# A change to a kernel

A Trainium2 kernel in raw Bass. Each change is traced through the code before it is run; then its result is given, and at the end why.

## The inputs

The reference program's inputs, by name, type and shape:

~~~text
x: float32 [16, 64, 256]
ctx_2048: float32 [16, 64, 256]
g_xattn: float32 [1]
g_ffn: float32 [1]
L0_xattn_gamma: float32 []
L0_ffn_w_gate: float32 [1024, 256]
L0_ffn_w_up: float32 [1024, 256]
L0_ffn_w_down: float32 [256, 1024]
L0_ffn_ln_weight: float32 [1024]
~~~

## The kernel

This version passes the check below. Parts that the changes do not touch are left out, as marked.

~~~python
import concourse.bass as bass
from concourse import mybir
from contextlib import ExitStack
F32 = mybir.dt.float32
BF16 = mybir.dt.bfloat16
ALU = mybir.AluOpType
ACT = mybir.ActivationFunctionType
AX = mybir.AxisListType
P = 128
UNITS, ROWS, COLS = 16, 64, 256
HEADS, DH = 8, 8
INNER = 1024
TILES = UNITS * ROWS // P
KC = COLS // P
IC = INNER // P
BUFS = 4
LN_EPS, CLIP_EPS, RMS_EPS = 1e-5, 1e-5, 1e-6
QMAX = 127.0
ROUND = 1.5 * 2.0 ** 23
SHIFT_ROW = 96
TWO_ONES = 1.0 + 0x3F80 / 2.0 ** 23
LEAD = 5
ITERS = UNITS // BUFS
DMA = 16
FREE = 2
FREE1 = 1
def high_half(ap):
    return ap.bitcast(BF16).rearrange("p (n two) -> p n two", two=2)[:, :, 1]
def build(nc, xh_d, kh_d, vt_d, xtok_d, gx_d, gf_d, gamma_d, wg_d, wu_d, wd_d, lnw_d, scr_q, scr_k, scr_o, scr_i, out_d):
    ctx = ExitStack()
    with ctx:
        def sb(name, shape, dt):
            return ctx.enter_context(nc.sbuf_tensor(name, shape, dt))
        def ps(name, shape, dt):
            return ctx.enter_context(nc.psum_tensor(name, shape, dt))
        def sem(name):
            return ctx.enter_context(nc.semaphore(name))
        FREE_N = HEADS * COLS
        HALF = FREE_N // 2
# ... lines 40 to 48 left out
        vt = sb("vt", [P, KC, UNITS * ROWS], F32)
        vw = sb("vw", [P, 2, KC, HEADS, 32], F32)
        pr = sb("pr", [P, 8, KC, COLS], F32)
        mx = sb("mx", [P, 2, 2 * HEADS], F32)
        mp = sb("mp", [2 * HEADS, 2, P], BF16)
        osb = sb("osb", [P, 2, COLS], F32)
# ... lines 55 to 65 left out
        ones = sb("ones", [P, P], F32)
        gates = sb("gates", [P, 3], F32)
        tg = sb("tg", [P, 2], F32)
        cx = sb("cx", [P, 1], F32)
        x1 = sb("x1", [P, TILES, COLS], F32)
        wf = sb("wf", [P, 3, 2 * INNER], F32)
        wt = sb("wt", [P, 3, 2 * INNER], BF16)
# ... lines 73 to 75 left out
        wsum = sb("wsum", [P, 3], F32)
        wmean = sb("wmean", [P, 3], F32)
        winv = sb("winv", [P, 3], F32)
        lnw = sb("lnw", [P, INNER], F32)
        cd = sb("cd", [P, 1], F32)
# ... lines 81 to 103 left out
        s2 = [ps(f"s2_{n}", [P, 2, 512], F32) for n in range(2)]
        mb = [ps(f"mb_{n}", [P, 512], F32) for n in range(2)]
        mtb = ps("mtb", [P, 512], F32)
        ob = ps("ob", [P, 2, COLS], F32)
        xtp = mb[0][:, 0:128].bitcast(BF16).rearrange("p (c n) -> p c n", c=KC)
        op_ = mb[1][:, 0:COLS]
        htp = mtb[:, :].bitcast(BF16).rearrange("p (c n) -> p c n", c=IC)
        xh_in = [sem(f"xh_in{n}") for n in range(2)]
        kh_in = [sem(f"kh_in{n}") for n in range(2)]
        vt_in = sem("vt_in"); gate_in = sem("gate_in")
        xtok_in = sem("xtok_in"); lnw_in = sem("lnw_in")
        w_in = [sem(f"w_in{n}") for n in range(3)]
        pool_step = sem("pool_step"); q_clear = sem("q_clear"); k_clear = sem("k_clear")
# ... lines 117 to 123 left out
        stack_in = [sem(f"stack_in{n}") for n in range(BUFS)]
        shift_in = [sem(f"shift_in{n}") for n in range(BUFS)]
        max_scored = sem("max_scored"); max_taken = sem("max_taken")
        max_turned = sem("max_turned"); max_cast = sem("max_cast"); max_cut = sem("max_cut")
        scored = sem("scored"); exp_done = sem("exp_done"); v_filled = sem("v_filled")
        pv_done = sem("pv_done"); o_copied = sem("o_copied")
        sums_out = sem("sums_out"); osb_free = sem("osb_free")
        shipped = [sem(f"shipped{n}") for n in range(2)]
        den_inv = sem("den_inv"); den_gated = sem("den_gated")
        inv_out = [sem(f"inv_out{n}") for n in range(2)]; inv_in = [sem(f"inv_in{n}") for n in range(2)]
        att_done = sem("att_done"); finished = sem("finished")
        tanhed = sem("tanhed"); gated = sem("gated")
        w_abs = sem("w_abs"); w_summed = sem("w_summed"); w_stat = sem("w_stat"); w_step = sem("w_step")
        w_ready = sem("w_ready")
# ... lines 138 to 146 left out
        passed = [sem(f"passed{n}") for n in range(4)]
        block = ctx.enter_context(nc.Block())
        STACK0 = [2 * DMA] * BUFS
        SHIFT = 2 * DMA
        STACK = 3 * DMA
        @block.sync
        def _(sp):
            for par in range(2):
                sp.sem_inc(o_out[par], DMA)
            for h in range(2):
                half = slice(h * HALF, (h + 1) * HALF)
                sp.dma_start(qf[:, half], xh_d[:, half]).then_inc(xh_in[h], DMA)
                sp.dma_start(kf[:, half], kh_d[:, half]).then_inc(kh_in[h], DMA)
            for n, g in enumerate((gx_d, gf_d, gamma_d)):
                sp.dma_start(gates[:, n:n + 1], g.rearrange("(a n) -> a n", a=1).to_broadcast((P, 1))).then_inc(gate_in, DMA)
            sp.dma_start(vt[:, :, :], vt_d.rearrange("(c p) n -> p c n", p=P)).then_inc(vt_in, DMA)
            sp.dma_start(wf[:, 0, :].rearrange("p (c n) -> p c n", c=KC), wg_d.rearrange("(c p) n -> p c n", p=P)).then_inc(w_in[0], DMA)
            sp.dma_start(wf[:, 1, :].rearrange("p (c n) -> p c n", c=KC), wu_d.rearrange("(c p) n -> p c n", p=P)).then_inc(w_in[1], DMA)
            sp.dma_start(wf[:, 2, :].rearrange("p (c n) -> p c n", c=IC), wd_d.rearrange("(c p) n -> p c n", p=P)).then_inc(w_in[2], DMA)
            def part_to_dram(scr, at, src, n, h):
                half = slice(h * HALF, (h + 1) * HALF)
                sp.dma_start(scr[:, at, :, half], src[:, n, half]).then_inc(parts_out[h], DMA)
            def parts_to_dram(h):
                for n, done in enumerate((k1_cast, k2_cast, k3_done)):
                    sp.wait_ge(done, h + 1)
                    part_to_dram(scr_k, n, kp, n, h)
                    if n < 2:
                        part_to_dram(scr_k, n + 3, kp, n, h)
                for n, done in enumerate((q1_cast, q2_cast, q3_done)):
                    sp.wait_ge(done, h + 1)
                    part_to_dram(scr_q, n, qp, n, h)
            def load_stack(unit, k, lo, n_cols, arrived):
                src = scr_q[bass.ds(unit, 1), :, :, lo:lo + n_cols].rearrange("o n d c -> (o n d) c")
                sp.dma_start(qs[0:9 * DH, k, lo:lo + n_cols],
                             bass.AP(src.tensor, src.offset, [[0, 3], [FREE_N, 3 * DH], [1, n_cols]])).then_inc(arrived, DMA)
                src = scr_k[bass.ds(unit, 1), :, :, lo:lo + n_cols].rearrange("o n d c -> (o n d) c")
                sp.dma_start(ks[0:9 * DH, k, lo:lo + n_cols],
                             bass.AP(src.tensor, src.offset, [[DH * FREE_N, 3], [FREE_N, 3 * DH], [1, n_cols]])).then_inc(arrived, DMA)
            parts_to_dram(0)
            sp.wait_ge(q_clear, 1)
            sp.wait_ge(k_clear, 1)
            sp.wait_ge(parts_out[0], 8 * DMA)
            load_stack(0, 0, 0, HALF, first_in)
            parts_to_dram(1)
            sp.wait_ge(parts_out[1], 8 * DMA)
            load_stack(0, 0, HALF, HALF, stack_in[0])
            for unit in range(1, BUFS):
                load_stack(unit, unit, 0, FREE_N, stack_in[unit])
            def next_stack(i, k):
                sp.wait_ge(scored, i * 16 + 4 * (k + 1))
                sp.sem_inc(passed[3], 1)
                sp.dma_start(qs[SHIFT_ROW:SHIFT_ROW + 2, k, :], zrow[:, :]).then_inc(stack_in[k], DMA)
                load_stack(i * BUFS + (k + BUFS), k, 0, FREE_N, stack_in[k])
            def shift_rows(i, k):
                buf = k % BUFS
                sp.wait_ge(max_cut, i * BUFS + (k + 1))
                for n in range(2):
                    row = qs[SHIFT_ROW + n:SHIFT_ROW + n + 1, buf, :].rearrange("o (h q) -> o h q", q=P)
                    sp.dma_start(row, mp[:, n, :]).then_inc(shift_in[buf], DMA)
            shift_rows(0, 0)
            shift_rows(0, 1)
            sp.dma_start(x1[:, :, :], xtok_d.rearrange("(t p) n -> p t n", p=P)).then_inc(xtok_in, DMA)
            sp.dma_start(lnw[:, :], lnw_d.rearrange("(a n) -> a n", a=1).to_broadcast((P, INNER))).then_inc(lnw_in, DMA)
            def inv_to_dram(i, m):
                sp.wait_ge(den_gated, i * 2 + (m + 1))
                sp.sem_inc(passed[3], 1)
                sp.dma_start(scr_i[bass.ds(i * 2 + m, 1)].rearrange("o p n -> (o p) n"),
                             inv[:, bass.ds(i * 2 + m, 1), :].rearrange("p o n -> p (o n)")).then_inc(inv_out[m % 2], DMA)
            def inv_by_token(i, m):
                par = m % 2
                sp.wait_ge(att_done, i * 2 + (m - 1 + FREE))
                sp.sem_inc(passed[3], 1)
                sp.wait_ge(inv_out[par], i * DMA + (m // 2 + 1) * DMA)
                sp.sem_inc(passed[3], 1)
                src = scr_i[bass.ds(i * 2 + m, 1)].rearrange("o p n -> (o p) n")
                src = bass.AP(src.tensor, src.offset, [[COLS, 2 * HEADS], [0, DH], [1, COLS]])
                sp.dma_start(invt[:, par, :], src).then_inc(inv_in[par], DMA)
            def turn(i, k, first, last):
                if not last:
                    next_stack(i, k)
                if k == 0 and not first:
                    inv_by_token(i, -2)
                if not last or k + 2 < BUFS:
                    shift_rows(i, k + 2)
                if k == 1 and not first:
                    inv_to_dram(i, -1)
                if k == 2 and not first:
                    inv_by_token(i, -1)
                if k == 3:
                    inv_to_dram(i, 0)
            for k in range(BUFS):
                turn(0, k, True, False)
            with sp.Fori(1, ITERS - 1) as i:
                for k in range(BUFS):
                    turn(i, k, False, False)
            for k in range(BUFS):
                turn(ITERS - 1, k, False, True)
            inv_by_token(ITERS - 1, 0)
            inv_to_dram(ITERS - 1, 1)
            inv_by_token(ITERS - 1, 1)
            out_v = out_d.rearrange("(t p) n -> t p n", p=P)
            with sp.Fori(0, TILES // 2) as i:
                for par in range(2):
                    sp.wait_ge(o_ready, i * 2 + (par + 1 + FREE1))
                    sp.sem_inc(passed[3], 1)
                    sp.dma_start(out_v[bass.ds(i * 2 + par, 1)].rearrange("o p n -> (o p) n"), ot[:, par, :]).then_inc(o_out[par], DMA)
            for par in range(2):
                sp.wait_ge(o_out[par], (TILES // 2 + 1) * DMA)
        @block.gpsimd
        def _(pool):
            pool.sem_inc(att_done, FREE)
            steps = [0]
            def step(ins):
                steps[0] += 1
                ins.then_inc(pool_step, 1)
                pool.wait_ge(pool_step, steps[0])
            step(nc.gpsimd.memset(mhalf[:, :], -0.5))
            nc.gpsimd.memset(ks[64:P, :, :].bitcast(F32), 0.0).then_inc(k_clear, 1)
            pool.wait_ge(k_clear, 1)
            for h in range(2):
                pool.wait_ge(var_eps, h + 1)
                nc.gpsimd.tensor_tensor(rs[:, 4 * h:4 * h + 4], ve[:, 4 * h:4 * h + 4], mhalf[:, 0:4], ALU.pow).then_inc(rstd, 1)
                half = slice(h * HALF, (h + 1) * HALF)
                pool.wait_ge(rk_done, h + 1)
                nc.gpsimd.tensor_tensor(kp[:, 2, half], rk[:, half], high_half(rk[:, half]), ALU.subtract).then_inc(k3_done, 1)
            step(nc.gpsimd.memset(zrow[:, :].bitcast(F32), 0.0))
            nc.gpsimd.memset(ks[SHIFT_ROW:SHIFT_ROW + 2, :, :].bitcast(F32), TWO_ONES).then_inc(consts, 1)
            pool.wait_ge(consts, 1)
            step(nc.gpsimd.memset(ones[:, :], 1.0))
# ... lines 276 to 280 left out
            for buf in range(2):
                for a in range(2):
                    step(nc.gpsimd.memset(vw[:, buf, :, 4 * a:4 * a + 4, 16 * a + 8:16 * a + 16], 1.0))
            pool.wait_ge(vt_in, DMA)
            def fill_values(unit, buf):
                for c in range(KC):
                    for a in range(2):
                        dst = vw[:, buf, c, 4 * a:4 * a + 4, 16 * a:16 * a + 8]
                        src = vt[:, c, bass.ds(unit * ROWS, ROWS)].rearrange("p (g a d) -> p g a d", a=2, d=DH)[:, :, a, :]
                        nc.gpsimd.tensor_copy(dst, src).then_inc(v_filled, 1)
            for unit in range(2):
                fill_values(unit, unit)
            for n in range(3):
                w, wr = wf[:, n, :], wt[:, n, :]
                pool.wait_ge(w_stat, 3)
                nc.gpsimd.tensor_scalar(w, w, winv[:, n:n + 1], ROUND, ALU.mult, ALU.add).then_inc(w_step, 1)
                pool.wait_ge(w_step, 2 * n + 1)
                nc.gpsimd.tensor_scalar(w, w, -ROUND, 1.0, ALU.add, ALU.mult).then_inc(w_step, 1)
                pool.wait_ge(w_step, 2 * n + 2)
                nc.gpsimd.tensor_scalar(wr, w, 1.0, -1.0, ALU.min, ALU.max).then_inc(w_ready, 1)
            def ship(i, k):
                r, tile, unit = k % 2, i * 2 + k // 2, i * BUFS + k
                pool.wait_ge(o_copied, i * BUFS + (k + 1 + 1))
                pool.sem_inc(passed[0], 1)
                pool.dma_start(scr_o[bass.ds(unit, 1)].rearrange("o p n -> (o p) n"), osb[:, r, :]).then_inc(sums_out, DMA)
                pool.wait_ge(sums_out, i * BUFS * DMA + (k + 1) * DMA)
                pool.sem_inc(osb_free, 1)
                base = scr_o[bass.ds(unit, 1)].rearrange("o p n -> (o p) n")
                pool.dma_start(num[ROWS * r:ROWS * (r + 1), bass.ds(tile, 1), :].rearrange("p o n -> p (o n)"),
                               bass.AP(base.tensor, base.offset, [[2 * DH * COLS, HEADS], [COLS, DH], [1, COLS]])).then_inc(shipped[r], DMA)
                base = scr_o[bass.ds(unit, 1), DH:DH + 1].rearrange("o p n -> (o p) n")
                pool.dma_start(den[ROWS * r:ROWS * (r + 1), bass.ds(tile, 1), :].rearrange("p o n -> p (o n)"),
                               bass.AP(base.tensor, base.offset, [[2 * DH * COLS, HEADS], [COLS // DH, DH], [1, COLS // DH]])).then_inc(shipped[r], DMA)
            def refill(i, k):
                pool.wait_ge(pv_done, i * 8 + (2 * (k + 2) + FREE))
                fill_values(i * BUFS + (k + 3), (k + 3) % 2)
            def add_attention(i, m):
                tile, par = i * 2 + m, m % 2
                att = num[:, bass.ds(tile, 1), :].rearrange("p o n -> p (o n)")
                xin = x1[:, bass.ds(tile, 1), :].rearrange("p o n -> p (o n)")
                pool.wait_ge(inv_in[par], i * DMA + (m // 2 + 1) * DMA)
                pool.sem_inc(passed[0], 1)
                nc.gpsimd.tensor_tensor(att, att, invt[:, par, :], ALU.mult).then_inc(att_done, 1)
                pool.wait_ge(att_done, i * 2 + (m + 1 + FREE))
                pool.sem_inc(passed[0], 1)
                nc.gpsimd.tensor_tensor(xin, xin, att, ALU.add).then_inc(finished, 1)
            def turn(i, k, first, last):
                ship(i, k)
                if not last or k + 3 < BUFS:
                    refill(i, k)
                if k % 2 == 0 and not first:
                    add_attention(i, k // 2 - 2)
            pool.wait_ge(xtok_in, DMA)
            pool.wait_ge(pv_done, 2 + FREE)
            fill_values(2, 0)
            for k in range(BUFS):
                turn(0, k, True, False)
            with pool.Fori(1, ITERS - 1) as i:
                for k in range(BUFS):
                    turn(i, k, False, False)
            for k in range(BUFS):
                turn(ITERS - 1, k, False, True)
            def rstd_x(n, t0, count):
                pool.wait_ge(a_var, n + 1)
                nc.gpsimd.tensor_tensor(rs2[:, t0:t0 + count], ve2[:, t0:t0 + count], mhalf[:, 0:count], ALU.pow).then_inc(a_rstd, 1)
            def rstd_h(t, par):
                pool.wait_ge(b_var, t + 1)
                nc.gpsimd.tensor_tensor(rh[:, par:par + 1], vh[:, par:par + 1], mhalf[:, 0:1], ALU.pow).then_inc(b_rstd, 1)
            def weigh(t, par, first):
                pool.wait_ge(z_done, t * 2 + 2)
                if not first:
                    pool.wait_ge(y_max, t - 1)
                nc.gpsimd.tensor_tensor(y[:, par, :], z[:, par, :, :].rearrange("p a n -> p (a n)"), lnw[:, :], ALU.mult).then_inc(y_done, 1)
            def scale_y(t, par, first):
                pool.wait_ge(y_scale, t + 1)
                if not first:
                    pool.wait_ge(y_int, t)
                pool.sem_inc(passed[0], 1)
                nc.gpsimd.tensor_scalar(yr, y[:, par, :], sh[:, par:par + 1], ROUND, ALU.mult, ALU.add).then_inc(y_scaled, 1)
                pool.wait_ge(y_scaled, t + 1)
            def period(t, m, lo, hi):
                par = m % 2
                if m - 1 >= lo and m - 1 < hi:
                    rstd_h(t + (m - 1), 1 - par)
                if m < hi:
                    weigh(t + m, par, lo == 0 and m < 2)
                if m - 1 >= lo and m - 1 < hi:
                    scale_y(t + (m - 1), 1 - par, lo == 0 and m - 1 < 1)
# ... lines 369 to 378 left out
                    period(i * 2, m, -9, 99)
            period(0, TILES, 0, TILES)
        @block.scalar
        def _(act):
            act.sem_inc(exp_done, FREE)
            act.sem_inc(osb_free, FREE)
            act.sem_inc(o_copied, 1)
            def cast(dst, n, src, h, ready, at, done):
                half = slice(h * HALF, (h + 1) * HALF)
                act.wait_ge(ready, at)
                nc.scalar.activation(dst[:, n, half], high_half(src[:, half]), ACT.Copy).then_inc(done, 1)
            cast(kp, 0, kf, 0, kh_in[0], DMA, k1_cast)
            cast(kp, 0, kf, 1, kh_in[1], DMA, k1_cast)
            for h in range(2):
                cast(kp, 1, rk, h, rk_done, h + 1, k2_cast)
                cast(qp, 0, qf, h, normed, 4 * (h + 1), q1_cast)
                cast(qp, 1, rq, h, rq_done, h + 1, q2_cast)
            act.wait_ge(gate_in, 3 * DMA)
            nc.scalar.activation(tg[:, :], gates[:, 0:2], ACT.Tanh).then_inc(tanhed, 1)
            def exps(i, b):
                act.wait_ge(pv_done, i * 8 + (b + 1))
                for pair in range(2):
                    act.wait_ge(scored, i * 16 + (2 * b + pair + 1))
                    slot = 4 * (b % 2) + 2 * pair
                    nc.scalar.activation(pr[:, slot:slot + 2, :, :].rearrange("p h c n -> p h (c n)"), s2[pair][:, :, :],
                                         ACT.Exp, scale=float(DH) ** -0.5).then_inc(exp_done, 1)
            def copy_sums(i, k):
                r = k % 2
                act.wait_ge(osb_free, i * BUFS + (k + 1))
                act.wait_ge(pv_done, i * 8 + (2 * k + 2 + FREE))
                nc.scalar.activation(osb[:, r, :], ob[:, r, :], ACT.Copy).then_inc(o_copied, 1)
            def cast_maxima(i, k):
                first = isinstance(i, int) and i == 0 and k == 0
                act.wait_ge(max_turned, i * BUFS + (k + 1))
                if not first:
                    act.wait_ge(shift_in[(k - 1) % BUFS], i * SHIFT + ((k - 1) // BUFS + 1) * SHIFT)
                nc.scalar.activation(mp[:, 0, :], mtb[0:2 * HEADS, 0:P], ACT.Copy).then_inc(max_cast, 1)
            cast_maxima(0, 0)
            cast_maxima(0, 1)
# ... lines 418 to 435 left out
            def copy_xt(t, first):
                act.wait_ge(x_turned, t + 1)
                if not first:
                    act.wait_ge(gu_done, t * 2)
                nc.scalar.activation(xt[:, :, :], xtp, ACT.Copy).then_inc(x_copied, 1)
            def silu(t, first):
                for h in range(2):
                    act.wait_ge(gu_done, t * 2 + (h + 1))
                    if not first:
                        act.wait_ge(z_done, t * 2 + (h - 1))
                    act.sem_inc(passed[1], 1)
                    nc.scalar.activation(sg[:, h, :], s2[h][:, 0, :], ACT.Silu,
                                         scale=gsc[:, bass.ds(t, 1)]).then_inc(silued, 1)
            def square(t, par, first):
                act.wait_ge(z_done, t * 2 + 2)
                if not first:
                    act.wait_ge(squared, t)
                    act.wait_ge(b_var, t - 1)
                nc.scalar.activation(sq[:, :], z[:, par, :, :].rearrange("p a n -> p (a n)"), ACT.Square,
                                     accum_out=ss[:, par:par + 1]).then_inc(squared, 1)
            def to_int(t):
                act.wait_ge(y_scaled, t + 1)
                act.wait_ge(h_turned, t + FREE1)
                nc.scalar.activation(yi[:, :], yr, ACT.Copy, bias=-ROUND).then_inc(y_int, 1)
            def period(t, m, lo, hi):
                par = m % 2
                if m - 2 >= lo and m - 2 < hi:
                    to_int(t + (m - 2))
                if m < hi:
                    square(t + m, par, lo == 0 and m < 2)
                if m + 2 < hi:
                    copy_xt(t + (m + 2), False)
                if m + 1 < hi:
                    silu(t + (m + 1), False)
# ... lines 470 to 482 left out
        def _(dve):
# ... lines 484 to 486 left out
            for h in range(2):
# ... lines 488 to 500 left out
                for j in heads:
                    cols = qf[:, j * COLS:(j + 1) * COLS]
                    nc.vector.tensor_scalar(cols, cols, mv[:, j, 0:1], rs[:, j:j + 1], ALU.subtract, ALU.mult).then_inc(normed, 1)
                dve.wait_ge(normed, 4 * h + 4)
                nc.vector.tensor_tensor(rq[:, half], qf[:, half], high_half(qf[:, half]), ALU.subtract).then_inc(rq_done, 1)
                dve.wait_ge(rq_done, h + 1)
                nc.vector.tensor_tensor(qp[:, 2, half], rq[:, half], high_half(rq[:, half]), ALU.subtract).then_inc(q3_done, 1)
            dve.wait_ge(tanhed, 1)
            nc.vector.tensor_scalar(cx[:, :], tg[:, 0:1], gates[:, 2:3], None, ALU.mult).then_inc(gated, 1)
            def maxima(i, b, cut=None):
                unit, a = b // 2, b % 2
                if a == 0 and not (isinstance(i, int) and i == 0 and b < 4):
                    dve.wait_ge(max_turned, i * 4 + (unit - 1))
                for h in range(4):
                    dve.wait_ge(max_scored, i * 32 + (4 * b + h + 1))
                    j = 4 * a + h
                    nc.vector.tensor_reduce(mx[:, unit % 2, 2 * j:2 * j + 2], mb[h % 2][:, :].rearrange("p (c n) -> p c n", c=KC),
                                            axis=AX.X, op=ALU.max, negate=True).then_inc(max_taken, 1)
                    if cut is not None and h == 1:
                        cut_maxima(i, cut)
            def cut_maxima(i, k):
                dve.wait_ge(max_cast, i * BUFS + (k + 1))
                nc.vector.tensor_tensor(mp[:, 1, :], mtb[0:2 * HEADS, 0:P], mp[:, 0, :], ALU.subtract).then_inc(max_cut, 1)
            def invert(i, m):
                tile = i * 2 + m
                for r in range(2):
                    dve.wait_ge(shipped[r], i * 4 * DMA + (m + 1) * 2 * DMA)
                d = den[:, bass.ds(tile, 1), :].rearrange("p o n -> p (o n)")
                v = inv[:, bass.ds(tile, 1), :].rearrange("p o n -> p (o n)")
                nc.vector.reciprocal(d, d).then_inc(den_inv, 1)
                dve.wait_ge(den_inv, i * 2 + (m + 1))
                nc.vector.tensor_scalar(v, d, cx[:, 0:1], None, ALU.mult).then_inc(den_gated, 1)
            for b in range(8):
                maxima(0, b, b // 2 - 1 if b in (2, 4, 6) else None)
                if b == LEAD - 1:
                    dve.wait_ge(w_summed, 1)
                    nc.vector.tensor_scalar(wmean[:, :], mtb[:, P:P + 3], 1.0 / (COLS * INNER), CLIP_EPS,
                                            ALU.mult, ALU.max).then_inc(w_stat, 1)
                    dve.wait_ge(w_stat, 1)
                    nc.vector.reciprocal(winv[:, :], wmean[:, :]).then_inc(w_stat, 1)
                    nc.vector.tensor_scalar(cd[:, :], wmean[:, 2:3], tg[:, 1:2], 1.0 / QMAX, ALU.mult, ALU.mult).then_inc(w_stat, 1)
            dve.wait_ge(gated, 1)
            def turn(i, first):
                for b in range(8):
                    maxima(i + 1, b, b // 2 - 1 if b % 2 == 0 else None)
                    if b == 0 and not first:
                        invert(i, -1)
                    if b == 4:
                        invert(i, 0)
            turn(0, True)
            with dve.Fori(1, ITERS - 1) as i:
                turn(i, False)
            cut_maxima(ITERS - 1, BUFS - 1)
            invert(ITERS - 1, -1)
            def quantise_x(n, t0, count):
                tiles, cols = range(t0, t0 + count), slice(t0, t0 + count)
                for t in tiles:
                    dve.wait_ge(finished, t + 1)
                    nc.vector.bn_stats(st2[:, t, :], x1[:, t, :]).then_inc(a_stat, 1)
                for t in tiles:
                    dve.wait_ge(a_stat, t + 1)
                    nc.vector.bn_aggr(mv2[:, t, :], st2[:, t, :]).then_inc(a_mean, 1)
                dve.wait_ge(a_mean, t0 + count)
                nc.vector.tensor_scalar(ve2[:, cols], mv2[:, cols, 1], LN_EPS, None, ALU.add).then_inc(a_var, 1)
                dve.wait_ge(a_rstd, n + 1)
                for t in tiles:
                    nc.vector.tensor_scalar(xn[:, t, :], x1[:, t, :], mv2[:, t, 0:1], rs2[:, t:t + 1],
                                            ALU.subtract, ALU.mult).then_inc(a_normed, 1)
                for t in tiles:
                    dve.wait_ge(a_normed, t + 1)
                    nc.vector.tensor_reduce(am[:, t:t + 1], xn[:, t, :], axis=AX.X, op=ALU.max,
                                            apply_absolute_value=True).then_inc(a_max, 1)
                dve.wait_ge(a_max, t0 + count)
                nc.vector.tensor_scalar(ams[:, cols], am[:, cols], CLIP_EPS, 1.0 / QMAX, ALU.max, ALU.mult).then_inc(a_scale, 1)
                dve.wait_ge(a_scale, 2 * n + 1)
                nc.vector.reciprocal(asc[:, cols], ams[:, cols]).then_inc(a_scale, 1)
                nc.vector.tensor_scalar(usc[:, cols], ams[:, cols], wmean[:, 1:2], None, ALU.mult).then_inc(scales, 1)
                nc.vector.tensor_scalar(gsc[:, cols], ams[:, cols], wmean[:, 0:1], None, ALU.mult).then_inc(scales, 1)
                dve.wait_ge(scales, 3 * n + 1)
                nc.vector.scalar_tensor_tensor(out=us2[:, cols], in0=usc[:, cols], scalar=1.0 / INNER, in1=usc[:, cols],
                                               op0=ALU.mult, op1=ALU.mult).then_inc(scales, 1)
                dve.wait_ge(a_scale, 2 * n + 2)
                for t in tiles:
                    last = nc.vector.tensor_scalar(xn[:, t, :], xn[:, t, :], asc[:, t:t + 1], ROUND, ALU.mult, ALU.add)
                    last.then_inc(a_round, 1)
                for t in tiles:
                    dve.wait_ge(a_round, t + 1)
                    nc.vector.tensor_scalar(xi[:, t, :], xn[:, t, :], -ROUND, None, ALU.add).then_inc(x_int, 1)
            def gate_up(t, par, first):
                for h in range(2):
                    dve.wait_ge(silued, t * 2 + (h + 1))
                    if not first and h == 0:
                        dve.wait_ge(squared, t - 1)
                        dve.wait_ge(y_done, t - 1)
                    nc.vector.tensor_tensor(z[:, par, h, :], s2[h][:, 1, :], sg[:, h, :], ALU.mult).then_inc(z_done, 1)
            def mean_square(t, par):
                dve.wait_ge(squared, t + 1)
                nc.vector.tensor_scalar(vh[:, par:par + 1], ss[:, par:par + 1], us2[:, bass.ds(t, 1)], RMS_EPS,
                                        ALU.mult, ALU.add).then_inc(b_var, 1)
# ... lines 600 to 614 left out
            def copy_ht(t):
                dve.wait_ge(h_turned, t + (1 + FREE1))
                dve.wait_ge(down_done, t + FREE1)
                nc.vector.tensor_copy(ht[:, :, :], htp).then_inc(h_copied, 1)
            def result(t, par, stored):
                dve.wait_ge(down_done, t + (1 + FREE1))
                dve.wait_ge(o_out[par], stored)
                xin = x1[:, bass.ds(t, 1), :].rearrange("p o n -> p (o n)")
                nc.vector.scalar_tensor_tensor(out=ot[:, par, :], in0=op_, scalar=osc[:, par:par + 1], in1=xin,
                                               op0=ALU.mult, op1=ALU.add).then_inc(o_ready, 1)
            def period(t, m, lo, hi, stored):
                par = m % 2
                if m - 1 >= lo and m - 1 < hi:
                    mean_square(t + (m - 1), 1 - par)
                if m < hi:
                    gate_up(t + m, par, lo == 0 and m < 2)
                if m - 2 >= lo and m - 2 < hi:
                    copy_ht(t + (m - 2))
                if m - 2 >= lo and m - 2 < hi:
                    result(t + (m - 2), par, stored)
                if m - 1 >= lo and m - 1 < hi:
                    scale_h(t + (m - 1), 1 - par)
# ... lines 637 to 649 left out
        def _(pe):
# ... lines 651 to 653 left out
            def buf_of(b):
                return b // 2 % BUFS
            def columns(stack, b, j, c):
                return stack[:, buf_of(b), j * COLS + c * P:j * COLS + (c + 1) * P]
            def head(stack, b, j):
                return stack[:, buf_of(b), j * COLS:(j + 1) * COLS]
            def score_for_max(i, b, h):
                start = isinstance(i, int) and i == 0 and b == 0
                j = 4 * (b % 2) + h
                if start and h == 0:
                    pe.wait_ge(first_in, 2 * DMA)
                elif h == 0 and (b % 2 == 0 or isinstance(i, int) and i == 0 and b == 1):
                    pe.wait_ge(stack_in[buf_of(b)], i * STACK + (b // 8 * STACK + STACK0[buf_of(b)]))
                if not (start and h < 2):
                    pe.wait_ge(max_taken, i * 32 + (4 * b + h - 1))
                for c in range(KC):
                    mm = nc.tensor.matmul(mb[h % 2][:, c * COLS:(c + 1) * COLS], columns(qs, b, j, c), head(ks, b, j),
                                          start=True, stop=True)
                mm.then_inc(max_scored, 1)
            def score(i, b, h):
                j = 4 * (b % 2) + h
                pair = h // 2
                if h == 0 and b % 2 == 0:
                    pe.wait_ge(shift_in[buf_of(b)], i * SHIFT + (b // 8 + 1) * SHIFT)
                if h % 2 == 0:
                    pe.wait_ge(exp_done, i * 16 + (2 * b + pair + 1))
                for c in range(KC):
                    mm = nc.tensor.matmul(s2[pair][:, h % 2, c * COLS:(c + 1) * COLS], columns(ks, b, j, c), head(qs, b, j),
                                          start=True, stop=True)
                if h % 2:
                    mm.then_inc(scored, 1)
            def values(i, b):
                unit, a = b // 2, b % 2
                r = unit % 2
                pe.wait_ge(exp_done, i * 16 + (2 * b + 2 + FREE))
                if a == 0:
                    pe.wait_ge(v_filled, i * 16 + 4 * (unit + 1))
                    pe.wait_ge(o_copied, i * 4 + (unit + 1))
                for c in range(KC):
                    for g in range(4):
                        mm = nc.tensor.matmul(ob[32 * g:32 * g + 32, r, :], vw[:, r, c, 4 * a + g, :],
                                              pr[:, 4 * (b % 2) + g, c, :],
                                              start=(a == 0 and c == 0), stop=(a == 1 and c == KC - 1))
                mm.then_inc(pv_done, 1)
            def turn_maxima(i, k):
                if not (isinstance(i, int) and i == 0 and k == 0):
                    pe.wait_ge(max_cut, i * 4 + k)
                pe.wait_ge(max_taken, i * 32 + 8 * (k + 1))
                nc.tensor.transpose(mtb[0:2 * HEADS, 0:P], mx[:, k % 2, :], ident[:, :]).then_inc(max_turned, 1)
            def batch(i, b, more_max, more_scores, turn):
                for h in range(4):
                    if more_max:
                        score_for_max(i, b + LEAD, h)
                    if more_scores:
                        score(i, b + 1, h)
                values(i, b)
                if turn:
                    turn_maxima(i, b // 2 + 2)
            pe.wait_ge(consts, 3)
            pe.wait_ge(q_clear, 1)
            pe.wait_ge(k_clear, 1)
            for b in range(LEAD):
                for h in range(4):
                    score_for_max(0, b, h)
                if b % 2:
                    turn_maxima(0, b // 2)
            pe.wait_ge(max_cut, 2)
            pe.wait_ge(w_abs, 3)
            nc.tensor.matmul(mtb[:, P:P + 3], ones[:, :], wsum[:, :], start=True, stop=True).then_inc(w_summed, 1)
            for h in range(4):
                score(0, 0, h)
            with pe.Fori(0, ITERS - 1) as i:
                for b in range(8):
                    batch(i, b, True, True, b % 2 == 0)
            for b in range(8):
                batch(ITERS - 1, b, b + LEAD < 8, b < 7, b % 2 == 0 and b // 2 + 2 < BUFS)
            def turn_x(t, first):
                pe.wait_ge(x_int, t + 1)
                if not first:
                    pe.wait_ge(x_copied, t)
                for c in range(KC):
                    mm = nc.tensor.transpose(xtp[:, c, :], xi[:, t, c * P:(c + 1) * P] if isinstance(t, int)
                                             else xi[:, bass.ds(t, 1), c * P:(c + 1) * P].rearrange("p o n -> p (o n)"), identb[:, :])
                mm.then_inc(x_turned, 1)
            def gate_up(t, first):
                pe.wait_ge(x_copied, t + 1)
                for h in range(2):
                    if not first:
                        pe.wait_ge(z_done, t * 2 + (h - 1))
                    for n, w in enumerate((wgt, wut)):
                        for c in range(KC):
                            mm = nc.tensor.matmul(s2[h][:, n, :], xt[:, c, :], w[:, c, h * 512:(h + 1) * 512],
                                                  start=(c == 0), stop=(c == KC - 1))
                    mm.then_inc(gu_done, 1)
            def turn_h(t):
                pe.wait_ge(y_int, t + 1)
                pe.wait_ge(h_copied, t + FREE1)
                for c in range(IC):
                    mm = nc.tensor.transpose(htp[:, c, :], yi[:, c * P:(c + 1) * P], identb[:, :])
                mm.then_inc(h_turned, 1)
            def down(t):
                pe.wait_ge(h_copied, t + (1 + FREE1))
                pe.wait_ge(o_ready, t + FREE1)
                for c in range(IC):
                    mm = nc.tensor.matmul(op_, ht[:, c, :], wdt[:, c, :], start=(c == 0), stop=(c == IC - 1))
                mm.then_inc(down_done, 1)
            def period(t, m, lo, hi):
                if m - 2 >= lo and m - 2 < hi:
                    turn_h(t + (m - 2))
                if m + 2 < hi:
                    turn_x(t + (m + 2), False)
                if m + 1 < hi:
                    gate_up(t + (m + 1), False)
                if m - 2 >= lo and m - 2 < hi:
                    down(t + (m - 2))
# ... lines 769 to 779 left out
def kernel(**inputs):
# ... lines 781 to 784 left out
    def by_head_row(t):
        return t.reshape(UNITS, HEADS // 2, 2, DH, COLS).transpose(0, 3, 2, 1, 4).reshape(P, HEADS * COLS)
# ... lines 787 to 801 left out
    args = [nc.dram_tensor(k, v.shape, mybir.dt.from_np(v.dtype), kind="ExternalInput").ap() for k, v in arrays.items()]
    scratch = [nc.dram_tensor("scr_q", (UNITS, 3, DH, HEADS * COLS), BF16, kind="Internal").ap(),
               nc.dram_tensor("scr_k", (UNITS, 5, DH, HEADS * COLS), BF16, kind="Internal").ap(),
               nc.dram_tensor("scr_o", (UNITS, P, COLS), F32, kind="Internal").ap(),
               nc.dram_tensor("scr_i", (TILES, P, COLS // DH), F32, kind="Internal").ap()]
    out = nc.dram_tensor("out_x", (UNITS * ROWS, COLS), F32, kind="ExternalOutput").ap()
# ... lines 808 to 811 left out
~~~

## The check

Each version is built for the chip and then run in the instruction-level simulator with its race detector on. The run must end, and the outputs must be finite and agree with the reference within bounds. A version can fail by a data race, a semaphore race, a deadlock, NaN or inf, wrong values, a read of memory that it has not written, or a refusal by the build. The simulator fills memory that was never written with NaN and refuses most reads of bytes that still belong to an earlier tile.

## Change 1, to the kernel above

~~~diff
--- before.py
+++ after.py
@@ -107,6 +107,7 @@
         ob = ps("ob", [P, 2, COLS], F32)
         xtp = mb[0][:, 0:128].bitcast(BF16).rearrange("p (c n) -> p c n", c=KC)
         op_ = mb[1][:, 0:COLS]
+        wsp = mb[1][:, COLS:COLS + 3]
         htp = mtb[:, :].bitcast(BF16).rearrange("p (c n) -> p c n", c=IC)
         xh_in = [sem(f"xh_in{n}") for n in range(2)]
         kh_in = [sem(f"kh_in{n}") for n in range(2)]
@@ -159,10 +160,6 @@
                 sp.dma_start(kf[:, half], kh_d[:, half]).then_inc(kh_in[h], DMA)
             for n, g in enumerate((gx_d, gf_d, gamma_d)):
                 sp.dma_start(gates[:, n:n + 1], g.rearrange("(a n) -> a n", a=1).to_broadcast((P, 1))).then_inc(gate_in, DMA)
-            sp.dma_start(vt[:, :, :], vt_d.rearrange("(c p) n -> p c n", p=P)).then_inc(vt_in, DMA)
-            sp.dma_start(wf[:, 0, :].rearrange("p (c n) -> p c n", c=KC), wg_d.rearrange("(c p) n -> p c n", p=P)).then_inc(w_in[0], DMA)
-            sp.dma_start(wf[:, 1, :].rearrange("p (c n) -> p c n", c=KC), wu_d.rearrange("(c p) n -> p c n", p=P)).then_inc(w_in[1], DMA)
-            sp.dma_start(wf[:, 2, :].rearrange("p (c n) -> p c n", c=IC), wd_d.rearrange("(c p) n -> p c n", p=P)).then_inc(w_in[2], DMA)
             def part_to_dram(scr, at, src, n, h):
                 half = slice(h * HALF, (h + 1) * HALF)
                 sp.dma_start(scr[:, at, :, half], src[:, n, half]).then_inc(parts_out[h], DMA)
@@ -187,6 +184,7 @@
             sp.wait_ge(k_clear, 1)
             sp.wait_ge(parts_out[0], 8 * DMA)
             load_stack(0, 0, 0, HALF, first_in)
+            sp.dma_start(vt[:, :, :], vt_d.rearrange("(c p) n -> p c n", p=P)).then_inc(vt_in, DMA)
             parts_to_dram(1)
             sp.wait_ge(parts_out[1], 8 * DMA)
             load_stack(0, 0, HALF, HALF, stack_in[0])
@@ -205,6 +203,9 @@
                     sp.dma_start(row, mp[:, n, :]).then_inc(shift_in[buf], DMA)
             shift_rows(0, 0)
             shift_rows(0, 1)
+            sp.dma_start(wf[:, 0, :].rearrange("p (c n) -> p c n", c=KC), wg_d.rearrange("(c p) n -> p c n", p=P)).then_inc(w_in[0], DMA)
+            sp.dma_start(wf[:, 1, :].rearrange("p (c n) -> p c n", c=KC), wu_d.rearrange("(c p) n -> p c n", p=P)).then_inc(w_in[1], DMA)
+            sp.dma_start(wf[:, 2, :].rearrange("p (c n) -> p c n", c=IC), wd_d.rearrange("(c p) n -> p c n", p=P)).then_inc(w_in[2], DMA)
             sp.dma_start(x1[:, :, :], xtok_d.rearrange("(t p) n -> p t n", p=P)).then_inc(xtok_in, DMA)
             sp.dma_start(lnw[:, :], lnw_d.rearrange("(a n) -> a n", a=1).to_broadcast((P, INNER))).then_inc(lnw_in, DMA)
             def inv_to_dram(i, m):
@@ -224,16 +225,16 @@
             def turn(i, k, first, last):
                 if not last:
                     next_stack(i, k)
-                if k == 0 and not first:
-                    inv_by_token(i, -2)
+                if k == 3 and not first:
+                    inv_to_dram(i, -1)
                 if not last or k + 2 < BUFS:
                     shift_rows(i, k + 2)
+                if k == 0 and not first:
+                    inv_to_dram(i, -2)
                 if k == 1 and not first:
-                    inv_to_dram(i, -1)
-                if k == 2 and not first:
+                    inv_by_token(i, -2)
+                if k == 3 and not first:
                     inv_by_token(i, -1)
-                if k == 3:
-                    inv_to_dram(i, 0)
             for k in range(BUFS):
                 turn(0, k, True, False)
             with sp.Fori(1, ITERS - 1) as i:
@@ -241,9 +242,9 @@
                     turn(i, k, False, False)
             for k in range(BUFS):
                 turn(ITERS - 1, k, False, True)
-            inv_by_token(ITERS - 1, 0)
-            inv_to_dram(ITERS - 1, 1)
-            inv_by_token(ITERS - 1, 1)
+            for m in range(2):
+                inv_to_dram(ITERS - 1, m)
+                inv_by_token(ITERS - 1, m)
             out_v = out_d.rearrange("(t p) n -> t p n", p=P)
             with sp.Fori(0, TILES // 2) as i:
                 for par in range(2):
@@ -290,19 +291,12 @@
                         nc.gpsimd.tensor_copy(dst, src).then_inc(v_filled, 1)
             for unit in range(2):
                 fill_values(unit, unit)
-            for n in range(3):
-                w, wr = wf[:, n, :], wt[:, n, :]
-                pool.wait_ge(w_stat, 3)
-                nc.gpsimd.tensor_scalar(w, w, winv[:, n:n + 1], ROUND, ALU.mult, ALU.add).then_inc(w_step, 1)
-                pool.wait_ge(w_step, 2 * n + 1)
-                nc.gpsimd.tensor_scalar(w, w, -ROUND, 1.0, ALU.add, ALU.mult).then_inc(w_step, 1)
-                pool.wait_ge(w_step, 2 * n + 2)
-                nc.gpsimd.tensor_scalar(wr, w, 1.0, -1.0, ALU.min, ALU.max).then_inc(w_ready, 1)
-            def ship(i, k):
+            def send(i, k):
+                pool.wait_ge(o_copied, i * BUFS + (k + 1 + FREE1))
+                pool.sem_inc(passed[0], 1)
+                pool.dma_start(scr_o[bass.ds(i * BUFS + k, 1)].rearrange("o p n -> (o p) n"), osb[:, k % 2, :]).then_inc(sums_out, DMA)
+            def fetch(i, k):
                 r, tile, unit = k % 2, i * 2 + k // 2, i * BUFS + k
-                pool.wait_ge(o_copied, i * BUFS + (k + 1 + 1))
-                pool.sem_inc(passed[0], 1)
-                pool.dma_start(scr_o[bass.ds(unit, 1)].rearrange("o p n -> (o p) n"), osb[:, r, :]).then_inc(sums_out, DMA)
                 pool.wait_ge(sums_out, i * BUFS * DMA + (k + 1) * DMA)
                 pool.sem_inc(osb_free, 1)
                 base = scr_o[bass.ds(unit, 1)].rearrange("o p n -> (o p) n")
@@ -312,8 +306,8 @@
                 pool.dma_start(den[ROWS * r:ROWS * (r + 1), bass.ds(tile, 1), :].rearrange("p o n -> p (o n)"),
                                bass.AP(base.tensor, base.offset, [[2 * DH * COLS, HEADS], [COLS // DH, DH], [1, COLS // DH]])).then_inc(shipped[r], DMA)
             def refill(i, k):
-                pool.wait_ge(pv_done, i * 8 + (2 * (k + 2) + FREE))
-                fill_values(i * BUFS + (k + 3), (k + 3) % 2)
+                pool.wait_ge(pv_done, i * 8 + (2 * (k + 1) + FREE))
+                fill_values(i * BUFS + (k + 2), k % 2)
             def add_attention(i, m):
                 tile, par = i * 2 + m, m % 2
                 att = num[:, bass.ds(tile, 1), :].rearrange("p o n -> p (o n)")
@@ -325,14 +319,14 @@
                 pool.sem_inc(passed[0], 1)
                 nc.gpsimd.tensor_tensor(xin, xin, att, ALU.add).then_inc(finished, 1)
             def turn(i, k, first, last):
-                ship(i, k)
-                if not last or k + 3 < BUFS:
+                if not last or k + 2 < BUFS:
                     refill(i, k)
-                if k % 2 == 0 and not first:
-                    add_attention(i, k // 2 - 2)
+                send(i, k)
+                if not (first and k == 0):
+                    fetch(i, k - 1)
+                if k >= 2 and not first:
+                    add_attention(i, k - 4)
             pool.wait_ge(xtok_in, DMA)
-            pool.wait_ge(pv_done, 2 + FREE)
-            fill_values(2, 0)
             for k in range(BUFS):
                 turn(0, k, True, False)
             with pool.Fori(1, ITERS - 1) as i:
@@ -340,6 +334,7 @@
                     turn(i, k, False, False)
             for k in range(BUFS):
                 turn(ITERS - 1, k, False, True)
+            fetch(ITERS - 1, BUFS - 1)
             def rstd_x(n, t0, count):
                 pool.wait_ge(a_var, n + 1)
                 nc.gpsimd.tensor_tensor(rs2[:, t0:t0 + count], ve2[:, t0:t0 + count], mhalf[:, 0:count], ALU.pow).then_inc(a_rstd, 1)
@@ -382,7 +377,7 @@
         def _(act):
             act.sem_inc(exp_done, FREE)
             act.sem_inc(osb_free, FREE)
-            act.sem_inc(o_copied, 1)
+            act.sem_inc(o_copied, FREE1)
             def cast(dst, n, src, h, ready, at, done):
                 half = slice(h * HALF, (h + 1) * HALF)
                 act.wait_ge(ready, at)
@@ -532,26 +527,35 @@
                 nc.vector.tensor_scalar(v, d, cx[:, 0:1], None, ALU.mult).then_inc(den_gated, 1)
             for b in range(8):
                 maxima(0, b, b // 2 - 1 if b in (2, 4, 6) else None)
-                if b == LEAD - 1:
-                    dve.wait_ge(w_summed, 1)
-                    nc.vector.tensor_scalar(wmean[:, :], mtb[:, P:P + 3], 1.0 / (COLS * INNER), CLIP_EPS,
-                                            ALU.mult, ALU.max).then_inc(w_stat, 1)
-                    dve.wait_ge(w_stat, 1)
-                    nc.vector.reciprocal(winv[:, :], wmean[:, :]).then_inc(w_stat, 1)
-                    nc.vector.tensor_scalar(cd[:, :], wmean[:, 2:3], tg[:, 1:2], 1.0 / QMAX, ALU.mult, ALU.mult).then_inc(w_stat, 1)
             dve.wait_ge(gated, 1)
             def turn(i, first):
                 for b in range(8):
                     maxima(i + 1, b, b // 2 - 1 if b % 2 == 0 else None)
-                    if b == 0 and not first:
+                    if b == 2 and not first:
                         invert(i, -1)
-                    if b == 4:
+                    if b == 6:
                         invert(i, 0)
             turn(0, True)
             with dve.Fori(1, ITERS - 1) as i:
                 turn(i, False)
             cut_maxima(ITERS - 1, BUFS - 1)
+            dve.wait_ge(w_summed, 1)
+            nc.vector.tensor_scalar(wmean[:, :], wsp, 1.0 / (COLS * INNER), CLIP_EPS, ALU.mult, ALU.max).then_inc(w_stat, 1)
+            dve.wait_ge(w_stat, 1)
+            nc.vector.reciprocal(winv[:, :], wmean[:, :]).then_inc(w_stat, 1)
+            nc.vector.tensor_scalar(cd[:, :], wmean[:, 2:3], tg[:, 1:2], 1.0 / QMAX, ALU.mult, ALU.mult).then_inc(w_stat, 1)
+            dve.wait_ge(w_stat, 3)
+            def ternary(n):
+                w = wf[:, n, :]
+                nc.vector.tensor_scalar(w, w, winv[:, n:n + 1], ROUND, ALU.mult, ALU.add).then_inc(w_step, 1)
+                dve.wait_ge(w_step, 2 * n + 1)
+                nc.vector.tensor_scalar(w, w, -ROUND, 1.0, ALU.add, ALU.min).then_inc(w_step, 1)
+                dve.wait_ge(w_step, 2 * n + 2)
+                nc.vector.tensor_scalar(wt[:, n, :], w, -1.0, None, ALU.max).then_inc(w_ready, 1)
+            ternary(0)
+            ternary(1)
             invert(ITERS - 1, -1)
+            ternary(2)
             def quantise_x(n, t0, count):
                 tiles, cols = range(t0, t0 + count), slice(t0, t0 + count)
                 for t in tiles:
@@ -682,19 +686,20 @@
                                           start=True, stop=True)
                 if h % 2:
                     mm.then_inc(scored, 1)
-            def values(i, b):
+            def values(i, b, c):
                 unit, a = b // 2, b % 2
                 r = unit % 2
-                pe.wait_ge(exp_done, i * 16 + (2 * b + 2 + FREE))
-                if a == 0:
+                if c == 0:
+                    pe.wait_ge(exp_done, i * 16 + (2 * b + 2 + FREE))
+                if a == 0 and c == 0:
                     pe.wait_ge(v_filled, i * 16 + 4 * (unit + 1))
                     pe.wait_ge(o_copied, i * 4 + (unit + 1))
-                for c in range(KC):
-                    for g in range(4):
-                        mm = nc.tensor.matmul(ob[32 * g:32 * g + 32, r, :], vw[:, r, c, 4 * a + g, :],
-                                              pr[:, 4 * (b % 2) + g, c, :],
-                                              start=(a == 0 and c == 0), stop=(a == 1 and c == KC - 1))
-                mm.then_inc(pv_done, 1)
+                for g in range(4):
+                    mm = nc.tensor.matmul(ob[32 * g:32 * g + 32, r, :], vw[:, r, c, 4 * a + g, :],
+                                          pr[:, 4 * (b % 2) + g, c, :],
+                                          start=(a == 0 and c == 0), stop=(a == 1 and c == KC - 1))
+                if c == KC - 1:
+                    mm.then_inc(pv_done, 1)
             def turn_maxima(i, k):
                 if not (isinstance(i, int) and i == 0 and k == 0):
                     pe.wait_ge(max_cut, i * 4 + k)
@@ -706,7 +711,8 @@
                         score_for_max(i, b + LEAD, h)
                     if more_scores:
                         score(i, b + 1, h)
-                values(i, b)
+                    if h % 2:
+                        values(i, b, h // 2)
                 if turn:
                     turn_maxima(i, b // 2 + 2)
             pe.wait_ge(consts, 3)
@@ -717,9 +723,6 @@
                     score_for_max(0, b, h)
                 if b % 2:
                     turn_maxima(0, b // 2)
-            pe.wait_ge(max_cut, 2)
-            pe.wait_ge(w_abs, 3)
-            nc.tensor.matmul(mtb[:, P:P + 3], ones[:, :], wsum[:, :], start=True, stop=True).then_inc(w_summed, 1)
             for h in range(4):
                 score(0, 0, h)
             with pe.Fori(0, ITERS - 1) as i:
@@ -727,6 +730,9 @@
                     batch(i, b, True, True, b % 2 == 0)
             for b in range(8):
                 batch(ITERS - 1, b, b + LEAD < 8, b < 7, b % 2 == 0 and b // 2 + 2 < BUFS)
+                if b == 2:
+                    pe.wait_ge(w_abs, 3)
+                    nc.tensor.matmul(wsp, ones[:, :], wsum[:, :], start=True, stop=True).then_inc(w_summed, 1)
             def turn_x(t, first):
                 pe.wait_ge(x_int, t + 1)
                 if not first:
~~~

### Trace

1. The diff, hunk by hunk.
- `wsp = mb[1][:, COLS:COLS + 3]`: a view of PSUM bank `mb[1]`, columns 256 to 258.
- SP: the `vt` load moves after `load_stack(0, 0, 0, HALF, first_in)`; the three `wf` loads (`w_in`) move after `shift_rows(0, 1)`.
- SP `turn`: `inv_to_dram` and `inv_by_token` move; the tail becomes a loop over m.
- Pool: the ternary loop leaves (`w_stat`, `w_step`, `w_ready`); `ship` splits into `send` and `fetch` (`sums_out`, `osb_free`, `shipped`); `refill` fills unit k+2; `add_attention` moves to k = 2, 3.
- ACT: the literal 1 becomes `FREE1`, the same value.
- DVE: weight statistics move after the loops; `ternary` is new; `invert` moves to b = 2 and 6.
- PE: `values` splits by c; the `wsum` matmul moves to batch b = 2 of the last trip; `max_cut` 2 and `w_abs` waits go from the prologue.

2. Does `wsp` collide with the maxima in `mb[1]`? The last user is `score_for_max(3, 7, 3)`, issued in batch b = 2 since 2+5 = 7. That batch ends with `turn_maxima(3, 3)`, whose wait is `max_taken` >= 96+32 = 128, all 4·32 reductions. The matmul follows. DVE reads under `w_summed`. The next writer is `down` into `op_`, behind `h_copied`, which DVE raises after its `w_stat` wait has seen the read complete. A single `start=True` matmul needs no older bits. Closed by `pe.wait_ge(max_taken, i * 32 + 8 * (k + 1))`.

3. What did the removed `max_cut` 2 guard? It kept `mtb` free for the old sum, which no longer goes there. `turn_maxima(0, 2)` still waits `max_cut` >= 2.

4. Can the later loads starve anyone? Pool raises `k3_done` twice and sets its constants before `pool.wait_ge(vt_in, DMA)`, so the parts and the first stack do not need `vt`. The `wf` loads follow `max_cut` >= 2, reached by DVE at b = 4, h = 1, after both ACT prologue casts. The producer of `w_abs` is left out; the printed ACT lines before 418 contain no wait on `w_in`, and its position cannot be checked further. `x1` follows without another wait.

5. Is `ternary` ordered? `w_abs` >= 3 precedes the matmul; `w_summed` precedes the statistics; `w_stat` >= 3 precedes `winv`. Steps wait 1, 2; 3, 4; 5, 6 on `w_step`. The arithmetic is round, min 1, max -1: the same clip as before. `w_ready` still reaches 3; its consumer's wait is left out. SBUF operands are legal for VectorE, and the in-place pattern overlaps exactly.

6. `values` by halves. c = 0 is issued after h = 1 and waits `exp_done` for both pairs of batch b, the same level that `score(i, b+1, 2)` waits for. Those exponentials need scores of b, issued one batch earlier. Start falls at a = 0, c = 0, stop at a = 1, c = 1; `pv_done` rises once per batch at c = 1. Scores between go to other banks, so no bit of `ob` is cleared mid-group. A new requirement is `o_copied` >= 4i+unit+1 before h = 2 of the next batch's scores. If ACT placed `copy_sums(U-1)` after `exps(2U+1)`, this would hang; the order is in left-out lines. Placement after `exps(2U)` is safe. This remains a small open risk.

7. Refill. Turn 0 waits `pv_done` 4, so unit 0 is done, and fills unit 2 in buffer 0. In general turn U waits for U's two batches and fills U+2 in buffer U%2. The last trip fills units 14 and 15. `values` of unit U waits 4(U+1) fills, available at turn U-2. Closed.

8. `send`/`fetch`. Turn (i, 0) fetches k = -1: r = 1, tile 2i-1, unit 4i-1, wait 64i. The tail fetches unit 15 at 256. `copy_sums(U)` needs U-1 raises of `osb_free` beyond the 2, from `fetch(U-2)` in turn U-1 after `send(U-1)`: no cycle.

9. Can `fetch(U-1)`'s wait be met by the wrong increments? It waits `sums_out` >= 16U with `send(U-1)` and `send(U)` both possibly in flight. The Trainium skill's DMA page says that two DMAs in flight on one semaphore can fill a count early, since completions are per engine. Nothing explicit orders `send(U)` after the completion of `send(U-1)`; `osb_free` covers only U-2. On strict hardware reading this is a semaphore hazard. The sends have equal shape, on one queue, a unit of work apart.

10. Does the check see it? The kernel before the change already has `shipped[0]` receiving unit 4i+2's DMAs before DVE waits for unit 4i's: `invert(i, 0)` sat after maxima b = 4, with PE allowed past unit 4i+3. Nothing in the code compares that wait against completion except ordering on the same Pool queue together with the `sums_out` waits in `ship` between the two units' DMAs. It passes, which suggests, without proving, that one queue's increments count as ordered. The hazard of step 9 stays possible, not certain.

11. Inverse path counts. `invert(i, -1)` at (i+1, 2) needs `fetch(4i-1)` after `send(4i)`, hence batch (i, 1); PE is by then in (i, 6). `invert(i, 0)` at (i+1, 6) needs `send(4i+2)`, batch (i, 5). SP turn (i, 0) waits `den_gated` 2i-1, turn (i, 3) waits 2i: matching tiles 2i-2 and 2i-1. `inv_by_token(i, -2)` waits `att_done` 2i-1, that is tile 2i-4 consumed; `inv_out[0]` 16i fits.

12. Cycle test. Pool turn (i, 3) stops on tile 2i-1, which needs SP past `shift_rows(i, 5)`, hence the cut of (i+1, 1) at DVE b = 4, hence PE batch (i, 7). That batch needs unit 4i+3 filled (turn (i, 1)) and unit 4i+2 copied (`fetch(4i)`, turn (i, 1)). Both are earlier. Turn (i, 2) stops on tile 2i-2, needing the cut of (i, 3), at PE batch (i, 3): earlier too. Last trip: SP turn 3 waits `den_gated` 6 from `invert(3, -1)`, behind `ternary(1)`, whose sum needs only PE b = 2. SP has already issued the remaining shift rows. Tiles 6 and 7 finish in left-out lines, which are unchanged.

13. Weighing. Bank, count and cycle suspicions close on printed lines. Two are open: the shared `sums_out`, and ACT's copy order. The riskiest new access, `wsp`, is closed by `turn_maxima`'s `max_taken` 128. A pass is the likelier forecast, with a semaphore race next.

Verdict before the run: it passes the check (chance of passing: 64 in 100).

### Result

The version failed with a semaphore race.

~~~text
SemaphoreRace: Pool (I-419) waits for semaphore $150 sums_out >= 16, which can be met by Pool (I-409) (incremented it to 16) and also by Pool (I-417) (incremented it to 32): on hardware the wait may pass after either.
~~~

## Trying a fix

Step 9 found this hazard. I-419 is the wait in `fetch(0, 0)` for 16; I-409 is `send(0, 0)`, which it counts, and I-417 is `send(0, 1)`, issued before it. One semaphore per `osb` slot separates the sends and keeps the change's overlap.

~~~diff
--- before.py
+++ after.py
@@ -129,5 +129,5 @@
         scored = sem("scored"); exp_done = sem("exp_done"); v_filled = sem("v_filled")
         pv_done = sem("pv_done"); o_copied = sem("o_copied")
-        sums_out = sem("sums_out"); osb_free = sem("osb_free")
+        sums_out = [sem(f"sums_out{n}") for n in range(2)]; osb_free = sem("osb_free")
         shipped = [sem(f"shipped{n}") for n in range(2)]
         den_inv = sem("den_inv"); den_gated = sem("den_gated")
@@ -295,8 +295,8 @@
                 pool.wait_ge(o_copied, i * BUFS + (k + 1 + FREE1))
                 pool.sem_inc(passed[0], 1)
-                pool.dma_start(scr_o[bass.ds(i * BUFS + k, 1)].rearrange("o p n -> (o p) n"), osb[:, k % 2, :]).then_inc(sums_out, DMA)
+                pool.dma_start(scr_o[bass.ds(i * BUFS + k, 1)].rearrange("o p n -> (o p) n"), osb[:, k % 2, :]).then_inc(sums_out[k % 2], DMA)
             def fetch(i, k):
                 r, tile, unit = k % 2, i * 2 + k // 2, i * BUFS + k
-                pool.wait_ge(sums_out, i * BUFS * DMA + (k + 1) * DMA)
+                pool.wait_ge(sums_out[r], i * 2 * DMA + (k // 2 + 1) * DMA)
                 pool.sem_inc(osb_free, 1)
                 base = scr_o[bass.ds(unit, 1)].rearrange("o p n -> (o p) n")
~~~

The next send on a semaphore, `send(U+2)`, follows the wait of `fetch(U)` in Pool's program. The counts fit: k = 0 to 3 add 16, 16, 32, 32 to 32i, and k = -1 waits for 32i, the odd units through 4i-1. One more semaphore is needed. The main risks are a hidden race on `shipped`, whose fetches still overlap the waits of `invert`, and the left-out order on ACT; neither is made worse here. Chance of passing: 77 in 100.

The patched version passed the check.

The run confirms that separate semaphores remove the reported race and that the new counts let the program end; it was not made on a chip. The patch cures the fault and keeps the overlap of each send with the previous fetch, at the price of one semaphore. The `shipped` waits that the forecast names stay as they were: the check accepts them, which does not prove them safe on hardware.

## Why change 1 failed

An increment that a wait does not count is safe when it is ordered after the wait, or after the increments that the wait counted. That is the rule for a wait for at least a count. In `ship`, each wait on `sums_out` came before the next send could be issued, which met the first condition. After the change Pool issues `send(U)` before the wait for `send(U-1)`, and nothing orders `send(U)` after the completion of `send(U-1)`, so neither condition is met.

On a chip, `scr_o` could be read stale, and `osb_free` could let ACT overwrite `osb` while it is still being sent (not run).

The trace in hindsight. Step 9 found the pair and the deciding rule. Step 10 went wrong: "one queue's increments count as ordered" was inferred from `shipped` in a passing kernel, and step 13 then ranked the hazard as merely open. That pass did not show that the two sends were ordered, and the Trainium skill's DMA page denies completion order between DMAs on one queue.

The `shipped` lines that step 10 cites remain in the patched version, where `invert(i, 0)` sits at b = 6. It passed; whether a chip is safe there is unclear. The ACT order left open in step 6 is also unchanged there, and that version did not hang.

Step 11 is slightly off: maxima (i+1, 2) are scored in batch (i, 5), so PE is known only to have reached (i, 5), not (i, 6). Its conclusion stands.

To carry over. When a DMA and the wait for it are moved apart so that a second DMA on the same semaphore is issued between them, check that no wait for the earlier count can be filled by the later DMA; being on one queue does not order completions.
